# Start-up phase in natural node order: contiguous x and adjacency loads, permutation moved to the table stores and set gathers, deeper adjacency prefetch, and separate output views for the final stores

A Trainium2 kernel in Tile, reviewed for correctness before it was run.

## The reference

~~~python
import numpy as np
import jax
import jax.numpy as jnp
def _softmax(x, axis=-1):
    return jax.nn.softmax(x, axis=axis)
def _gelu(x):
    return jax.nn.gelu(x, approximate=True)
def _silu(x):
    return jax.nn.silu(x)
def _sigmoid(x):
    return jax.nn.sigmoid(x)
def _layernorm(x, axis=-1, eps=1e-5):
    m = jnp.mean(x, axis=axis, keepdims=True)
    v = jnp.var(x, axis=axis, keepdims=True)
    return (x - m) / jnp.sqrt(v + eps)
def _scatter_add(tgt, idx, src, axis=0):
    return tgt.at[idx].add(src)
def _segment_sum(src, seg, n):
    return jax.ops.segment_sum(src, seg, n)
kernel_name = 'mk_adj_resnorm_d1_adj_64_67bb22'
def setup_inputs(seed: int = 0):
    np.random.seed(seed)
    _w = jnp.asarray
    def _rec_inputs():
        import jax
        import jax.numpy as jnp
        _gk = jax.random.key(seed)
        x = -0.000929 + 1 * jax.random.normal(jax.random.fold_in(_gk, 1), (8, 2048, 64), jnp.float32)
        _w = (1.0 + jnp.arange(2048, dtype=jnp.float32)) ** -0.5
        _w = _w / _w.mean()
        _pij = jnp.clip(0.00390625 * _w[:, None] * _w[None, :], 0.0, 1.0)
        _a = jax.random.uniform(jax.random.fold_in(_gk, 2), (2048, 2048)) < _pij
        adj = _a.astype(jnp.int32)
        return x, adj
    x, adj = _rec_inputs()
    def _L0_gnn_setup():
        import jax, jax.numpy as jnp
        import numpy as np
        NEG = -1e+16
        LN_EPS = 1e-05
        def _gat_layer(h, mask, b):
            scores = jnp.einsum('...nd,...md->...nm', h, h)
            scores = jnp.where(mask, scores, NEG)
            attn = jax.nn.softmax(scores, axis=-1)
            return jnp.einsum('...nm,...md->...nd', attn, h) + b
        key = jax.random.key(seed)
        ks = jax.random.split(key, 6)
        B, N, C, H, D = (8, 2048, 64, 4, 64)
        x = jax.random.normal(ks[0], (B, N, C), dtype=jnp.float32)
        graph = jax.random.randint(ks[1], (N, N), 0, 2, dtype=jnp.int32)
        bnd_h = float(np.sqrt(6.0 / (C + D)))
        Wh = jax.random.uniform(ks[2], (H, D, C), jnp.float32, -bnd_h, bnd_h)
        bh = jnp.zeros((H, D), jnp.float32)
        bnd_o = float(np.sqrt(6.0 / (H * D + D)))
        Wo = jax.random.uniform(ks[3], (D, H * D), jnp.float32, -bnd_o, bnd_o)
        bo = jnp.zeros((D,), jnp.float32)
        gamma = jnp.ones((D,), jnp.float32)
        beta = jnp.zeros((D,), jnp.float32)
        return {'x': x, 'graph': graph, 'Wh': Wh, 'bh': bh, 'Wo': Wo, 'bo': bo, 'gamma': gamma, 'beta': beta}
    _L0_gnn_all = _L0_gnn_setup()
    _L0_gnn_in = {k: v for k, v in _L0_gnn_all.items() if k in ('Wh', 'bh', 'Wo', 'bo', 'gamma', 'beta', )}
    del _L0_gnn_all
    return {
        "x": x,
        "adj": adj,
        "L0_gnn_Wh": _L0_gnn_in["Wh"],
        "L0_gnn_bh": _L0_gnn_in["bh"],
        "L0_gnn_Wo": _L0_gnn_in["Wo"],
        "L0_gnn_bo": _L0_gnn_in["bo"],
        "L0_gnn_gamma": _L0_gnn_in["gamma"],
        "L0_gnn_beta": _L0_gnn_in["beta"],
    }
def reference(x, adj, L0_gnn_Wh, L0_gnn_bh, L0_gnn_Wo, L0_gnn_bo, L0_gnn_gamma, L0_gnn_beta):
    import jax
    import jax.numpy as jnp
    def _L0_gnn_ref(x, graph, Wh, bh, Wo, bo, gamma, beta):
        import jax, jax.numpy as jnp
        import numpy as np
        NEG = -1e+16
        LN_EPS = 1e-05
        def _gat_layer(h, mask, b):
            scores = jnp.einsum('...nd,...md->...nm', h, h)
            scores = jnp.where(mask, scores, NEG)
            attn = jax.nn.softmax(scores, axis=-1)
            return jnp.einsum('...nm,...md->...nd', attn, h) + b
        B, N, C = x.shape
        H, D, _ = Wh.shape
        mask = graph + jnp.eye(N, dtype=graph.dtype) > 0
        h = jnp.einsum('bnc,hdc->bhnd', x, Wh)
        out_h = _gat_layer(h, mask[None, None], bh[None, :, None, :])
        cat = jnp.transpose(out_h, (0, 2, 1, 3)).reshape(B, N, H * D)
        z = jax.nn.leaky_relu(cat, negative_slope=0.2)
        h2 = jnp.einsum('bnk,dk->bnd', z, Wo)
        out2 = _gat_layer(h2, mask[None], bo)
        z2 = jax.nn.leaky_relu(out2, negative_slope=0.2)
        mu = jnp.mean(z2, axis=-1, keepdims=True)
        var = jnp.mean(jnp.square(z2 - mu), axis=-1, keepdims=True)
        out = (z2 - mu) * jax.lax.rsqrt(var + LN_EPS) * gamma + beta
        return out
    x = _layernorm(x + _L0_gnn_ref(x, adj, L0_gnn_Wh, L0_gnn_bh, L0_gnn_Wo, L0_gnn_bo, L0_gnn_gamma, L0_gnn_beta), axis=-1)
    return x
~~~

## The kernel before

This version passed the check below.

Parts that the change does not touch are left out, as marked.

~~~python
from contextlib import ExitStack
import math
import ml_dtypes
import numpy as np
import concourse.bass as bass
import concourse.tile as tile
from concourse import mybir
from concourse.masks import make_identity
from concourse._compat import with_exitstack
F32 = mybir.dt.float32
I32 = mybir.dt.int32
BF16 = mybir.dt.bfloat16
U8 = mybir.dt.uint8
U16 = mybir.dt.uint16
AF = mybir.ActivationFunctionType
OP = mybir.AluOpType
AX = mybir.AxisListType
NEG = -1e16
EPS = 1e-5
SLOPE = 0.2
FMAX = 3.4028234663852886e38
HUB = 64
SET = 16
SPLIT = 64
ROT = ((12, 44, 56, 20, 60, 4, 28, 36, 32, 40, 36, 48, 48, 28, 4, 56),
       (20, 12, 0, 28, 16, 44, 44, 44, 36, 8, 8, 52, 52, 32, 20, 36))
PATTERN = 0x38000000
SHIFT1 = 78.0
SHIFT2 = 62.0
LOG_TOP = 83.0
LOG_LOW = -63.0
@with_exitstack
def general_kernel(ctx: ExitStack, tc: tile.TileContext, x, adj, Wh, bh, Wo, bo, gamma, beta, out):
    nc = tc.nc
    B, N, C = x.shape
    H, D, _ = Wh.shape
    P = 128
    NB = N // P
    GI = 2
    GR = GI * P
    NG = NB // GI
    HP = H // 2
    HALF = N // 2
    const = ctx.enter_context(tc.tile_pool(name="const", bufs=1))
    big = ctx.enter_context(tc.tile_pool(name="big", bufs=1))
    epool = ctx.enter_context(tc.tile_pool(name="epool", bufs=4 * GI))
    work = ctx.enter_context(tc.tile_pool(name="work", bufs=1))
    small = ctx.enter_context(tc.tile_pool(name="small", bufs=8))
    psum = ctx.enter_context(tc.tile_pool(name="psum", bufs=2, space=bass.MemoryType.PSUM))
    def slot(dtype, name):
        return epool.tile([P, N], dtype, tag="e", name=name)
    def bank(name):
        return psum.tile([P, 512], F32, tag="t", name=name)
    turn = [0]
    def evacuate(dst, src):
        turn[0] += 1
        if turn[0] % 2:
# ... lines 58 to 60 left out
    ident = const.tile([P, P], F32, name="ident")
    make_identity(nc, ident)
    whT = const.tile([P, H * D], F32, name="whT")
    woT = const.tile([P, HP, D], F32, name="woT")
    bh2 = const.tile([P, HP], F32, name="bh2")
    bo2 = const.tile([P, 1], F32, name="bo2")
    gam = const.tile([P, D], F32, name="gam")
    bet = const.tile([P, D], F32, name="bet")
    mhalf = const.tile([P, 2 * GI], F32, name="mhalf")
    nc.gpsimd.memset(mhalf, -0.5)
    xT = {}
    def load_x(bp):
        st = slot(F32, f"x{bp}").rearrange("p (c b d) -> p c b d", b=2, d=C)
        for b2 in range(2):
            nc.sync.dma_start(out=st[:, :, b2, :], in_=x[2 * bp + b2].rearrange("(c p) d -> p c d", p=P))
        return st
    def transpose_x(bp, st):
        xT[bp] = big.tile([P, N], F32, tag="xT", name=f"xT{bp}", bufs=2)
# ... lines 79 to 103 left out
    hNs = [big.tile([P, NB, 3, D], F32, name=f"hN{k}") for k in range(2)]
    h2N = big.tile([P, NB, 3, D], F32, name="h2N")
    h2T = big.tile([P, N], F32, name="h2T")
# ... lines 107 to 109 left out
    def load_mask(r):
# ... lines 111 to 114 left out
        bias[r] = const.tile([P, N], BF16, name=f"bias{r}")
        nc.gpsimd.tensor_scalar(bias[r], st, 0.0, NEG, OP.is_le, OP.mult)
    class Unit:
# ... lines 118 to 121 left out
        def prepare(self):
# ... lines 123 to 130 left out
            self.hT = big.tile([P, N], F32, tag="hT", name=f"hT{n}")
# ... lines 132 to 145 left out
        def scores(self, g, step):
# ... lines 147 to 149 left out
            if half == 0:
                if r not in bias:
                    load_mask(r)
                for j in range(2):
                    self.E[g, i, j] = (slot(F32, f"e{n}_{g}_{i}_{j}"),
                                       small.tile([P, 2], F32, tag="mx", name=f"mx{n}_{g}_{i}_{j}"))
            ps = [psum.tile([P, HALF], F32, tag="s", name=f"s{n}_{g}_{step}_{j}") for j in range(2)]
# ... lines 157 to 171 left out
        def values(self, g, between):
            n = self.n
            O = [psum.tile([P, GR], F32, tag=f"o{j}", name=f"o{n}_{g}_{j}", bufs=1) for j in range(2)]
            def turned(m):
# ... lines 176 to 180 left out
                t = work.tile([P, 512], F32, tag="et", name=f"et{n}_{g}_{m}", bufs=2)
# ... lines 182 to 201 left out
            rz = work.tile([P, GR], F32, tag="rz", name=f"rz{n}_{g}")
            z = work.tile([P, GR], F32, tag="z", name=f"z{n}_{g}")
# ... lines 204 to 228 left out
        def finish(self, g, z):
# ... lines 230 to 236 left out
            y = work.tile([P, K, D], F32, tag="y", name=f"y{n}_{g}", bufs=2)
            def norm(src, tag):
                st = small.tile([P, 4, K], F32, tag="st", name=f"st{n}_{g}_{tag}", bufs=2)
                sq = work.tile([P, K, D], F32, tag="rz", name=f"sq{n}_{g}_{tag}")
# ... lines 241 to 294 left out
    rest()
def member(k, s, ns):
    late = s >= SPLIT
    n = np.where(late, ns - SPLIT, SPLIT)
# ... lines 299 to 301 left out
def fast_kernel(ctx: ExitStack, tc: tile.TileContext, x, adj, Wh, bh, Wo, bo, gamma, beta, out, flag):
    nc = tc.nc
    B, N, C = x.shape
    H, D, _ = Wh.shape
    P = 128
    NB = N // P
    Q = B // 2
    HP = H // 2
    K1 = D + 1
    PW = 2 * K1
    ROW = Q * PW
    PO = 2 * (D + 1)
    NS = (N - HUB) // SET
    NG = NS // 2
    M = SET * H
    GM = 2 * Q * SET
    SEG, KEEP = 8, 32
    S10 = P // SET
    FIRST = 8 * S10
    NR = (NS + FIRST - 1) // FIRST
    HALFN = N // 2
    NHB = (NS + S10 - 1) // S10
    LINKED = float(np.array([PATTERN + N], np.int32).view(np.float32)[0])
    assert NS * SET == N - HUB and NS % 4 == 0 and M == HUB == 64 and GM == P
    assert NR == 2 and len(ROT[0]) == len(ROT[1]) == SET and SPLIT == FIRST
    ks = np.arange(SET)
    node_at = np.concatenate([np.arange(HUB)] + [member(k, np.arange(NS), NS) for k in range(SET)])
    assert sorted(node_at) == list(range(N)) and all(node_at[HUB::4] % 4 == 0)
    cuts = [0] + [p for p in range(1, N) if node_at[p] != node_at[p - 1] + 1] + [N]
    def spans(p0, n):
        for a, b in zip(cuts, cuts[1:]):
            lo, hi = max(a, p0), min(b, p0 + n)
            if lo < hi:
                yield lo, int(node_at[lo]), hi - lo
    row_sets = np.minimum(np.arange(NHB)[None, :] * S10 + np.arange(S10)[:, None], NS - 1)
    rows_of = np.stack([member(k, row_sets, NS) for k in range(SET)]).reshape(P, NHB)
    quads_of = np.full((P, (NS + 7) // 8, 2), B * N // 4, np.int32)
    for v in range((NS + 7) // 8):
        for t in range(4):
            for a in range(2):
                if 8 * v + 4 * a >= NS:
                    continue
                for f in range(2):
                    b = 2 * (t % 2) + t // 2 + 4 * f
                    quads_of[t * 32 + a * SET + ks, v, f] = (b * N + member(ks, np.int64(8 * v + 4 * a), NS)) // 4
    position = np.argsort(node_at)
    own_bits = np.zeros((NR, P, N // 2), np.int64)
    for r in range(NR):
        for p in range(P):
            h, s = p // 32 % 2, FIRST * r + p // 64 * 32 + p % 32
            own_bits[r, p] = position[h::2]
            for k in range(SET if s < NS else 0):
                m = int(member(k, np.int64(s), NS))
                if m % 2 == h:
                    own_bits[r, p, m // 2] += N << k
    w = SEG // 2
    own_bits = own_bits.reshape(NR, P, N // 2 // w, w).transpose(0, 1, 3, 2).reshape(NR, P, N // 2)
    powers_of = np.zeros((SET, S10, 4, 4, S10), np.float32)
    for k in range(SET):
        for i in range(S10):
            powers_of[k, i, np.arange(4), np.arange(4), i] = 1 << k
    powers_in = nc.inline_tensor(powers_of.reshape(P, P).astype(ml_dtypes.bfloat16), name="powers_in")
    rows_in = nc.inline_tensor(np.ascontiguousarray(rows_of, np.int32), name="rows_in")
    quads_in = nc.inline_tensor(np.ascontiguousarray(quads_of.reshape(P, -1), np.int32), name="quads_in")
    own_in = nc.inline_tensor(np.ascontiguousarray(own_bits, np.int32), name="own_in")
# ... lines 367 to 370 left out
    const = ctx.enter_context(tc.tile_pool(name="const", bufs=1))
    dram = ctx.enter_context(tc.tile_pool(name="scratch", bufs=1, space=bass.MemoryType.DRAM))
    stage = ExitStack()
    early = stage.enter_context(tc.tile_pool(name="early", bufs=1))
    ROWS = 10
    rowp = stage.enter_context(tc.tile_pool(name="rowp", bufs=ROWS))
    work = stage.enter_context(tc.tile_pool(name="work", bufs=2))
    begin = ExitStack()
    psum = begin.enter_context(tc.tile_pool(name="psum", bufs=2, space=bass.MemoryType.PSUM))
    def two(name, tag="s", **kw):
        return psum.tile([P, 2, 512], F32, tag=tag, name=name, **kw)
    def half(k):
        return slice(k * 64, (k + 1) * 64)
    def rows_tile(name):
        return rowp.tile([P, Q, PW], F32, tag="rows", name=name)
# ... lines 386 to 388 left out
    ident = const.tile([P, P], F32, name="ident")
    make_identity(nc, ident)
    identb = const.tile([P, P], BF16, name="identb")
    nc.vector.tensor_copy(identb, ident)
    share = [const.tile([P, n], F32, name=f"share{k}") for k, n in enumerate([HALFN, HALFN, HALFN, 512, 512, HALFN])]
    wnat = share[3][:, :H * C].rearrange("p (h c) -> p h c", h=H)
    whT = early.tile([P, H * D], F32, name="whT")
    gram = early.tile([P, H, P], F32, name="gram")
    wos = share[3][:D, H * C:H * C + H * D]
    woT = early.tile([P, HP, D], F32, name="woT")
    bhp = early.tile([P, HP], F32, name="bhp")
    bob = early.tile([P, 2, D], F32, name="bob")
    gam = const.tile([P, D], F32, name="gam")
    bet = const.tile([P, D], F32, name="bet")
    table1 = dram.tile([N, ROW], F32, name="table1")
    table2 = dram.tile([N, ROW], F32, name="table2")
    NV = (NS + 7) // 8
    rall = const.tile([P, NG + 2, 8], F32, name="rall")
    rall2 = const.tile([P, NV + 1, 8], F32, name="rall2")
    xT = early.tile([P, Q, N], F32, name="xT")
    own = const.tile([P, Q, NS * SET], F32, name="own")
    ownh = const.tile([P, 2, 2 * HUB], F32, name="ownh")
    keysi = const.tile([P, NS], I32, name="keysi")
    index = const.tile([P, NS], I32, name="index")
    mask = const.tile([P, NS, M], U8, name="mask")
    maskh = const.tile([P, NB, HUB * H], U8, name="maskh")
    maskt = const.tile([P, NHB, HUB], U8, name="maskt")
    es = [early.tile([P, 16 * M], F32, name=f"e{k}") for k in range(2)]
    rowts = [early.tile([P, PW], F32, name=f"rowt{k}") for k in range(4)]
    over = const.tile([P, 12], F32, name="over")
    shifts = const.tile([P, 4], F32, name="shifts")
    ones = const.tile([P, 1], F32, name="ones")
    bits = const.tile([P, SET], I32, name="bits")
    rows_at = const.tile([P, NHB], I32, name="rows_at")
    quads_at = const.tile([P, quads_of.shape[1] * 2], I32, name="quads_at")
    xrow = {}
    def start_x(i):
        t = xrow[i] = rows_tile(f"x{i}")
        nc.vector.memset(t[:, :, 0:PW:PW - 1], 1.0)
    def load_x(i):
        t = xrow[i]
        for p in range(2):
            for at, node, n in spans(i * P, P):
                (nc.scalar if i < 3 else nc.sync).dma_start(
                    out=t[at - i * P:at - i * P + n, :, 1 + p * D:1 + (p + 1) * D],
                    in_=x[p::2, node:node + n, :].rearrange("q n c -> n q c"))
    def save_x(i):
        nc.sync.dma_start(out=table1[i * P:(i + 1) * P, :], in_=xrow[i].rearrange("n q c -> n (q c)"))
    NCH = HALFN
    in_round = [min(FIRST, NS - FIRST * r) for r in range(NR)]
    pieces = list(range(NHB))
    for i in range(ROWS):
        start_x(i)
    nc.gpsimd.dma_start(out=rows_at, in_=rows_in.ap())
    load_x(0)
    hubraw = [e.bitcast(I32)[:HUB] for e in es]
    for r in range(2):
        nc.sync.dma_start(out=wnat[half(r)], in_=Wh.rearrange("h d c -> d h c"))
    for k in range(2):
        nc.sync.dma_start(out=hubraw[k], in_=adj[0:HUB, k * NCH:(k + 1) * NCH])
    nc.sync.dma_start(out=wos, in_=Wo)
    load_x(1)
    with nc.allow_non_contiguous_dma(reason="a few hundred bytes of parameters"):
        nc.gpsimd.dma_start(out=bhp, in_=bh.rearrange("(q e) d -> (e d) q", e=2))
    for k in range(2):
        nc.gpsimd.dma_start(out=bob[:, k, :], in_=bo.partition_broadcast(P))
    nc.gpsimd.dma_start(out=gam, in_=gamma.partition_broadcast(P))
    nc.gpsimd.dma_start(out=bet, in_=beta.partition_broadcast(P))
    nc.gpsimd.memset(shifts[:, 0:1], -SHIFT1)
    nc.gpsimd.memset(shifts[:, 1:2], -SHIFT2)
    nc.gpsimd.memset(shifts[:, 3:4], 255.0)
    nc.gpsimd.memset(gram, 0.0)
    powers = early.tile([P, P], BF16, name="powers")
    lift_by = early.tile([P, 32], BF16, name="lift_by")
    lift_to = early.tile([P, 512], BF16, name="lift_to")
    def make_powers():
        nc.gpsimd.dma_start(out=powers, in_=powers_in.ap())
        nc.gpsimd.memset(lift_by, 65536.0)
        nc.gpsimd.memset(lift_by[0:1], 8 * 65536.0)
        nc.gpsimd.memset(lift_to, 1.0)
    def weights():
# ... lines 470 to 475 left out
                                 start=True, stop=True)
        for r in range(2):
            nc.vector.tensor_copy(gram[half(r), :, half(r)], pw[half(r), r, :H * D].rearrange("c (h e) -> c h e", h=H))
            nc.scalar.copy(whT[half(r), :], pw[half(r), r, H * D:])
        po = two("po")
        for hp in range(HP):
            nc.tensor.matmul(po[:, 0, hp * D:(hp + 1) * D], wos[:, hp * P:(hp + 1) * P], ident[:D, :D], start=True, stop=True)
        nc.vector.tensor_copy(woT.rearrange("p q d -> p (q d)"), po[:, 0, :HP * D])
# ... lines 484 to 486 left out
    def leaky(cat, n, name):
        z = work.tile([P, HP, 2, n], F32, tag="z", name=name, bufs=3)
        for hp in range(HP):
            nc.scalar.activation(z[:, hp], cat[:, :, hp * n:(hp + 1) * n], AF.Identity, bias=bhp[:, hp:hp + 1], scale=1.0)
        return z
    def leak(z):
        f = z.rearrange("p q s n -> p (q s n)")
        nc.vector.scalar_tensor_tensor(f, f, SLOPE, f, OP.mult, OP.max)
    def project(ot, cat, n):
        for hp in range(HP):
# ... lines 497 to 501 left out
    spare = own.bitcast(BF16).rearrange("p q n -> p (q n)")
    hubm = spare[:HUB, :N]
    hubs = spare[:HUB, N:N + NS * SET]
    raws = [own.bitcast(I32).rearrange("p q n -> p (q n)")[:, k * N:(k + 1) * N] for k in (1, 2)]
    HW = HUB * H
    HV = HW // 4
    def hub_links():
        for at, node, n in spans(0, N):
            for k in range(2):
                lo, hi = max(node, k * NCH), min(node + n, (k + 1) * NCH)
                if lo < hi:
                    nc.vector.tensor_scalar(hubm[:, at + lo - node:at + hi - node], hubraw[k][:, lo - k * NCH:hi - k * NCH],
                                            1.0, 0.0, OP.min, OP.max)
        nc.vector.tensor_tensor(hubm[:, :HUB], hubm[:, :HUB], identb[:HUB, :HUB], OP.max)
    def hub_mask():
        pm = two("pm")
        for m in range(NB):
            nc.tensor.matmul(pm[:, m // 8, (m % 8) * HUB:(m % 8 + 1) * HUB], hubm[:, m * P:(m + 1) * P],
                             identb[:HUB, :HUB], start=True, stop=True)
        for k in range(2):
            dst = maskh[:, k * 8:(k + 1) * 8, :].rearrange("p m (n h) -> p (m n) h", h=H)
            src = pm[:, k, :8 * HUB].unsqueeze(2).to_broadcast([P, 8 * HUB, H])
            if k == 0:
                nc.vector.tensor_scalar(dst, src, 0.0, 255.0, OP.is_equal, OP.mult)
            else:
                nc.scalar.activation(dst, src, AF.Identity, bias=shifts[:, 3:4], scale=-255.0)
    def hub_sets(b):
        return b * S10, min(S10, NS - b * S10)
    def hub_by_sets(c):
        k = slice(c * SET // 4, (c + 1) * SET // 4)
        nc.scalar.copy(hubs.rearrange("n (s k) -> n s k", k=SET)[:, :, k],
                       hubm[:, HUB:].rearrange("n (k s) -> n s k", s=NS)[:, :, k])
    def hub_mask_sets():
        pm = two("pms")
        for b in range(NHB):
            s0, ns = hub_sets(b)
            nc.tensor.matmul(pm[:ns * SET, b // 8, b % 8 * HUB:(b % 8 + 1) * HUB],
                             hubs[:, s0 * SET:(s0 + ns) * SET], identb[:HUB, :HUB], start=True, stop=True)
        for b0, n in ((0, 8), (8, NHB - 9), (NHB - 1, 1)):
            np_ = hub_sets(b0)[1] * SET
            nc.vector.tensor_scalar(maskt[:np_, b0:b0 + n, :].rearrange("p b n -> p (b n)"),
                                    pm[:np_, b0 // 8, b0 % 8 * HUB:(b0 % 8 + n) * HUB], 0.0, 255.0, OP.is_equal, OP.mult)
    yh = share[5].rearrange("p (t n) -> p t n", t=2)
    def hub_columns():
        py = two("pyh")
        for t in range(2):
            for h in range(H):
                nc.tensor.matmul(py[:, t, h * 2 * HUB:(h + 1) * 2 * HUB], gram[:, h, :],
                                 xT[:, 2 * t:2 * t + 2, :HUB], start=True, stop=True)
            nc.vector.tensor_copy(yh[:, t, :].rearrange("p (n h) -> p n h", h=H),
                                  py[:, t, :H * 2 * HUB].rearrange("p (h n) -> p n h", h=H))
    def turn_x(i):
        tp = two(f"px{i}")
        turn(tp[:, 0, :], xrow[i])
        nc.scalar.copy(xT[:, :, i * P:(i + 1) * P], tp[:, 0, :].rearrange("c (q n) -> c q n", q=Q))
    def hub_scores(i, t):
        sp = two(f"sh{i}_{t}")
# ... lines 559 to 588 left out
    def hub_later(t, new):
        n = 2 * HUB
        osb = hub_osb[t]
        def turn_back():
# ... lines 593 to 596 left out
            ot = held["oth", t] = work.tile([P, H, n], F32, tag="ot", name=f"otbh{t}")
            nc.scalar.copy(ot.rearrange("c h (w n) -> c h w n", w=8),
                           pt.rearrange("c (w n) -> c w n", w=8)[:, :, :HV].rearrange("c w (n h) -> c h w n", h=H))
        def through_heads():
            cat = new(f"cath{t}", "C")
            project(held.pop(("oth", t)), cat, n)
            z = held["zh", t] = leaky(cat, n, f"zh{t}")
            leak(z)
        def to_table():
            z = held.pop(("zh", t))
            ph = new(f"hh{t}", "S")
            for p in range(2):
# ... lines 609 to 613 left out
            r = rowts[t]
            nc.vector.tensor_tensor(r[:n, 1:1 + P], ph[:n, 1, :P], bob[:n].rearrange("n p d -> n (p d)"), OP.add)
            dst = table2[:HUB, :].rearrange("n (q c) -> q n c", q=Q)
            for k in range(2):
                nc.sync.dma_start(out=dst[2 * t + k], in_=r[k * HUB:(k + 1) * HUB])
        return [turn_back, through_heads, to_table]
    hub_osb = {}
    keys = share[:2]
    cand = share[4][:, :SEG * KEEP]
    best = share[4][:, SEG * KEEP:SEG * KEEP + P]
    ahead = {}
    def load_adj(b):
        raw = raws[b % len(raws)]
        nc.gpsimd.indirect_dma_start(out=raw, out_offset=None, in_=adj,
                                     in_offset=bass.IndirectOffsetOnAxis(ap=rows_at[:, b:b + 1], axis=0))
        a = ahead[b] = early.tile([P, 2, HALFN], BF16, tag="a", name=f"a{b}", bufs=5)
        nc.gpsimd.tensor_scalar(a, raw.rearrange("p (c h) -> p h c", h=2), 1.0, 0.0, OP.min, OP.max)
    def make_keys(r, t3, new):
        blocks = range(8 * r + 4 * t3, min(8 * r + 4 * t3 + 4, NHB))
        pk = new(f"pk{r}_{t3}")
        for b in range(2):
# ... lines 635 to 637 left out
            for i, t in enumerate(blocks):
                for h in range(2):
                    c = (2 * t3 + h) * 32
                    nc.tensor.matmul(pk[c:c + 32, b, :], powers[:, i * 32:(i + 1) * 32], ahead[t][:, h, b * 512:(b + 1) * 512],
                                     start=False, stop=(t == blocks[-1]), tile_position=(0, c))
        part = slice(2 * t3 * 32, (2 * t3 + 2) * 32)
        w = SEG // 2
        kv = keys[r].bitcast(I32)[part].rearrange("p (j q) -> p j q", j=w)
        nc.vector.scalar_tensor_tensor(kv, pk[part].rearrange("p b c -> p (b c)").bitcast(I32).rearrange("p (q j) -> p j q", j=w),
                                       11, kv, OP.logical_shift_left, OP.bitwise_or)
    def pick(r):
        kv = keys[r].rearrange("p (j q) -> p j q", j=SEG // 2)
        ns = SEG // 2
        todo = []
        def top(src, dst, last):
            def job():
                nc.vector.max(out=dst, in_=src)
                if not last:
                    nc.vector.match_replace(out=src, in_to_replace=dst, in_values=src, imm_value=-1.0)
            return job
        def rest_of():
# ... lines 659 to 674 left out
        def slots():
# ... lines 676 to 679 left out
            t = work.tile([P, 8, SET], I32, tag="member", name=f"spare{r}").rearrange("p s k -> p (s k)")
# ... lines 681 to 686 left out
        def members(a, b):
            def job():
                w = b - a
                t = work.tile([P, 8, SET], I32, tag="member", name=f"member{a}")
# ... lines 691 to 695 left out
            return job
        for a in range(s0, s0 + n_r, 8):
            todo.append(members(a, min(a + 8, s0 + n_r)))
            todo[-1].later = a >= 16
        return todo
    rows = {}
    held = {}
    LEAD = 9
    RING = 4 * LEAD
# ... lines 705 to 708 left out
    def gather(table, s, layer, new):
        t = rows[layer, s] = new(f"g{layer}_{s}")
        bound = {} if layer == 2 and place(s) < RING else dict(bounds_check=N - 1, oob_is_err=False)
        nc.gpsimd.indirect_dma_start(out=t.rearrange("n q c -> n (q c)"), out_offset=None, in_=table,
                                     in_offset=bass.IndirectOffsetOnAxis(ap=index[:, s:s + 1], axis=0), **bound)
    def own_rows(m):
        s0, w = quad(m)
        t = held["x", m] = work.tile([P, 2 * GM], F32, tag="xo", name=f"xo{m}", bufs=2)
        src = xT[:, :, HUB:].rearrange("c q (k s) -> c s q k", s=NS)[:, s0:s0 + w]
        nc.gpsimd.tensor_copy(t[:, :w * Q * SET].rearrange("c (s q k) -> c s q k", s=w, q=Q), src)
    def columns(g, cat):
        n = quad(g // 2)[1] * Q * SET
        for k in range(2):
            nc.tensor.matmul(cat[:, k, :n], gram[:, g % 2 * 2 + k, :], held["x", g // 2][:, :n], start=True, stop=True)
    def keep_columns(g, cat):
        n = quad(g // 2)[1] * Q * SET
        if g % 2 == 0:
            held["y", g // 2] = work.tile([P, 2 * GM, H], F32, tag="yg", name=f"y{g // 2}", bufs=2)
        nc.scalar.copy(held["y", g // 2][:, :n, g % 2 * 2:g % 2 * 2 + 2], cat[:, :, :n].rearrange("p a n -> p n a"))
    def scores(g, sp):
        xt = held.pop(("T", 1, g)).rearrange("c j (q n) -> c j q n", q=Q)
        y = held["y", g // 2][:, g % 2 * GM:(g % 2 + 1) * GM, :].rearrange("p n h -> p (n h)")
        for j in range(2):
# ... lines 732 to 742 left out
    def lift(g):
        e = es[g % 2]
        nc.scalar.activation(e[:, :16 * M], e[:, :16 * M], AF.Exp, bias=shifts[:, 0:1], scale=1.0)
    OQ = 256
    def values(g, op):
# ... lines 748 to 755 left out
    def invert(g, op):
        v = op.rearrange("a j (k c) -> a (j k) c", k=2)[:, :, :2 * (D + 2)].rearrange("a w (s c) -> a w s c", s=2)
        osb = held["o", g] = work.tile([P, 4, 2, D], F32, tag="osb", name=f"osb{g}")
# ... lines 759 to 768 left out
    def keep_values(g, op):
        ot = held["ot", g] = work.tile([P, H, GM], F32, tag="ot", name=f"otb{g}")
        nc.scalar.copy(ot.rearrange("c h (w m) -> c h w m", w=4),
                       turned(op).rearrange("c w (m h) -> c h w m", h=H))
    def second_maps(g, ph):
        z = held.pop(("z", g))
        for hp in range(HP):
            for p in range(2):
                src = z[:, hp].rearrange("k s (w v n) -> k v s w n", w=4, v=2)[:, p]
                dst = ph[half(p), :].rearrange("k (w s n) -> k s w n", w=4, s=2)
                nc.tensor.matmul(dst, woT[:, hp, :], src, start=(hp == 0), stop=(hp == HP - 1))
    def keep_own(g, ph):
        t = held["own", g] = work.tile([P, GM], F32, tag="own", name=f"own{g}")
# ... lines 782 to 784 left out
    def second_rows(g, pr):
        nc.tensor.transpose(pr, held.pop(("own", g)), ident)
    def keep_rows(g, pr):
        r = rowts[g % 4]
        nc.vector.tensor_tensor(r[:GM, 1:1 + P], pr, bob[:GM].rearrange("n p d -> n (p d)"), OP.add)
        dst = table2[HUB:, :].rearrange("(n s) (q c) -> s q n c", s=NS, q=Q)
        for j in range(2):
            (nc.scalar if j and g >= NG - 2 else nc.sync).dma_start(out=dst[set0(g) + j], in_=r[j * Q * SET:(j + 1) * Q * SET])
    xbs = [early.tile([P, 8, D], F32, name="xb"), share[5][:, :8 * D].rearrange("p (b d) -> p b d", b=8)]
    table3 = dram.tile([NV + 1, P, 8 * D], F32, name="table3")
    x_quads = x.rearrange("b (g n) c -> (b g) (n c)", n=4)
    out_quads = out.rearrange("b (g n) c -> (b g) (n c)", n=4)
    def quad_index(v, f):
        return bass.IndirectOffsetOnAxis(ap=quads_at[:, 2 * v + f:2 * v + f + 1], axis=0)
    def load_own(v):
        t = xbs[v % len(xbs)]
        if v == NV:
            for p in range(2):
                nc.sync.dma_start(out=t[half(p), :Q], in_=x[p::2, :HUB, :].rearrange("q n c -> n q c"))
            return
        for f in range(2):
            nc.gpsimd.indirect_dma_start(out=t[:, 4 * f:4 * f + 4].rearrange("p w d -> p (w d)"), out_offset=None, in_=x_quads,
                                         in_offset=quad_index(v, f), bounds_check=B * N // 4 - 1, oob_is_err=False)
    def add_beta(v):
        t = xbs[v % len(xbs)]
        nc.vector.tensor_tensor(t, t, bet.unsqueeze(1).to_broadcast([P, 8, D]), OP.add)
        nc.sync.dma_start(out=table3[v], in_=t.rearrange("p b d -> p (b d)"))
    todo = {}
    def more(n):
        for _ in range(n):
            if pieces:
                load_adj(pieces.pop(0))
    more(1)
    make_powers()
    nc.gpsimd.memset(over, 0.0)
    nc.gpsimd.memset(cand, 0.0)
    more(1)
    hub_links()
    weights()
    turn_x(0)
    hub_mask()
    hub_columns()
    load_x(2)
    load_x(3)
    picks = []
    def some(n):
        for _ in range(n):
            if picks:
                picks.pop(0)()
    def turns():
        return bool(picks) and getattr(picks[0], "turns", False)
    pend = None
    saved = 0
    for i in range(NB):
        if ROWS <= i + 4 < NB:
            start_x(i + 4)
        if i + 4 < NB:
            load_x(i + 4)
        more(1 if i < 10 or i >= 12 else 0)
        if i in (0, 9):
            nc.sync.dma_start(out=keys[i // 9].bitcast(I32), in_=own_in.ap()[i // 9])
        for _ in range(0 if i < 3 else 1 if i < 8 else 2):
            if saved <= i:
                save_x(saved)
                saved += 1
        if i == 9:
            nc.sync.dma_start(out=quads_at, in_=quads_in.ap())
            nc.gpsimd.memset(rall[:, NG:, :], 1.0)
            nc.gpsimd.memset(rall2, 1.0)
            for k in range(SET):
                nc.gpsimd.memset(bits[:, k:k + 1], N << k)
            nc.gpsimd.memset(shifts[:, 2:3], EPS)
            nc.gpsimd.memset(ones, 1.0)
            for t in rowts + xbs[:1]:
                nc.gpsimd.memset(t, 1.0)
        for t in range(2):
# ... lines 861 to 863 left out
            if pend:
                hub_values(*pend)
            pend = i, t
            if t == 1 and i in (3, 7):
                make_keys(0, (i - 3) // 4, two)
                if i == 7:
                    picks = pick(0)
# ... lines 871 to 889 left out
    LOOK = 5
    for g in range(LOOK - 2):
        for j in range(2):
            gather(table1, 2 * g + j, 1, rows_tile)
    for t in range(2):
        hub_end(t)
    begin.close()
    psumk = ctx.enter_context(tc.tile_pool(name="psumk", bufs=1, space=bass.MemoryType.PSUM))
    bank = [psumk.tile([P, 512], F32, name=f"bank{k}") for k in range(2)]
    begin = ExitStack()
    psum1 = begin.enter_context(tc.tile_pool(name="psum1", reuse_waits="tile", bufs=1, space=bass.MemoryType.PSUM))
    def one(name, tag):
        return psum1.tile([P, 2, 512], F32, tag=tag, name=name)
    def late_two(name):
        return one(name, "S")
    NU = (NS + 3) // 4
# ... lines 906 to 983 left out
    for i in range(-3, NG + 3):
# ... lines 985 to 997 left out
        if 0 <= i + 2 < NG:
            t = held["T", 1, i + 2] = work.tile([P, 2, 512], F32, tag="xTg", name=f"xTg{i + 2}", bufs=3)
# ... lines 1000 to 1069 left out
    late = ctx.enter_context(tc.tile_pool(name="late", reuse_waits="tile", bufs=2))
    psum2 = ctx.enter_context(tc.tile_pool(name="psum2", reuse_waits="tile", bufs=1, space=bass.MemoryType.PSUM))
    def bank2(name, tag, bufs=1):
        return psum2.tile([P, 2, 512], F32, tag=tag, name=name, bufs=bufs)
    xts = [late.tile([P, 2, 512], F32, name=f"xts{k}", bufs=1) for k in range(4)]
    hrows = [late.tile([P, Q, PW], F32, name=f"hrows{k}", bufs=1) for k in range(6)]
    rowt2 = [late.tile([P, Q, PW], F32, name=f"rows2_{k}", bufs=1) for k in range(RING)]
    turned_e = psum2.tile([P, 512], F32, name="turned_e", bufs=1)
    def bank1(name):
        return psum2.tile([P, 512], F32, tag="T", name=name, bufs=3)
# ... lines 1080 to 1088 left out
    def scores2(u):
# ... lines 1090 to 1096 left out
        e = held["E", u] = late.tile([P, 4, P], F32, tag="eT", name=f"eT{u}", bufs=2)
# ... lines 1098 to 1105 left out
    def keep_scores(u, a):
# ... lines 1107 to 1109 left out
        nc.vector.tensor_tensor(es2[a][:, :, :w, a * SET:(a + 1) * SET], te.rearrange("p k (b n) -> p b k n", n=16)[:, :, :w, :SET],
                                on.unsqueeze(1).to_broadcast([P, 2 * Q, w, SET]), OP.mult)
    def values2(op, sets, e, a, more):
        for k, s in enumerate(sets):
            rw = rows.pop((2, s))
# ... lines 1115 to 1124 left out
    def norm(name, i, vals, dens, nb, store):
        y = late.tile([P, 8, D], F32, tag="y", name=f"y_{name}", bufs=6)[:, :nb]
        st = late.tile([P, 2, 8], F32, tag="st", name=f"st_{name}", bufs=6)[:, :, :nb]
        xr = late.tile([P, 8, D], F32, tag="xr", name=f"xr_{name}", bufs=3)
# ... lines 1129 to 1147 left out
        def centre(k):
            def square():
                sqs[k] = late.tile([P, 8, D], F32, tag="sq", name=f"sq{k}_{name}", bufs=4)[:, :nb]
                nc.scalar.square(flat(sqs[k]), flat(y))
            def job():
                nc.vector.scalar_tensor_tensor(y, col(st[:, k, :]), -1.0 / D, y, OP.mult, OP.add)
                acts.append(square)
            return job
        def var(k):
            def root():
                v = roots[k]
                nc.scalar.activation(v, v, AF.Ln, bias=shifts[:, 2:3], scale=1.0 / D)
                nc.scalar.activation(v, v, AF.Exp, scale=-0.5)
            def job():
                roots[k] = late.tile([P, 8], F32, tag="var", name=f"var{k}_{name}", bufs=6)[:, :nb]
                nc.vector.tensor_reduce(roots[k], sqs.pop(k), AX.X, OP.add)
                acts.append(root)
            return job
        def scale(k):
            nc.vector.tensor_tensor(y, y, col(roots[k]), OP.mult)
        def again():
            scale(0)
            nc.vector.tensor_tensor(y, y, row(gam), OP.mult)
            nc.vector.tensor_tensor(y, y, xr[:, :nb], OP.add)
        def end():
# ... lines 1173 to 1176 left out
    def norm_sets(v, op):
        w = min(4, NS - 8 * v)
        def store(y):
            for f in range(2):
                nc.gpsimd.indirect_dma_start(out=out_quads, out_offset=quad_index(v, f), in_=y[:, 4 * f:4 * f + 4].rearrange("p w d -> p (w d)"),
                                             in_offset=None, bounds_check=B * N // 4 - 1, oob_is_err=False)
        view = op[:, :, :4 * W2].rearrange("p f (w c) -> p f w c", w=4)[:, :, :w]
        return norm(f"s{v}", v, view[:, :, :, 1:1 + D], view, 2 * w, store)
    def norm_hub(op):
        def store(y):
            for p in range(2):
                nc.sync.dma_start(out=out[p::2, :HUB, :].rearrange("q n c -> n q c"), in_=y[half(p)])
        view = op[:, :4 * W2].rearrange("p (q c) -> p q c", q=Q)
        return norm("h", NV, view[:, :, 1:1 + D], view, Q, store)
    jobs = {}
    def spread(u, parts, ahead=True):
        for k, part in enumerate(parts):
            for t in range(2):
                at = jobs.setdefault((u + k, t), [])
                if k == 0 and ahead:
                    at[:0] = part[t]
                else:
                    at.extend(part[t])
    def work_on(u, t):
        for job in jobs.pop((u, t), ()):
            job()
    def turn2(u, part):
        for s in part:
# ... lines 1205 to 1207 left out
            turn(tp, rows[2, s])
            nc.scalar.copy(xts[pair(s) % 4][:, s % 2, :], tp)
    tot = late.tile([P, 8], F32, name="tot", bufs=1)
    def range_of(k, r):
        f = r.rearrange("p g k -> p (g k)")
        nc.vector.tensor_reduce(tot[:, 2 * k:2 * k + 1], f, AX.X, OP.add)
        nc.vector.tensor_reduce(tot[:, 2 * k + 1:2 * k + 2], f, AX.X, OP.min)
        nc.vector.tensor_scalar(tot[:, 2 * k:2 * k + 1], tot[:, 2 * k:2 * k + 1], math.exp(-LOG_LOW), None, OP.is_lt)
        nc.vector.tensor_scalar(tot[:, 2 * k + 1:2 * k + 2], tot[:, 2 * k + 1:2 * k + 2], math.exp(-LOG_TOP), None, OP.is_gt)
# ... lines 1217 to 1219 left out
    def in_limits():
# ... lines 1221 to 1223 left out
        fl = late.tile([1, 1], I32, name="fl", bufs=1)
# ... lines 1225 to 1279 left out
def gat_kernel(tc: tile.TileContext, x, adj, Wh, bh, Wo, bo, gamma, beta, out):
    nc = tc.nc
    with tc.tile_pool(name="flags", bufs=1, space=bass.MemoryType.DRAM) as pool:
        flag = pool.tile([1, 1], I32, name="flag")
# ... lines 1284 to 1288 left out
_INS = ["x", "adj", "L0_gnn_Wh", "L0_gnn_bh", "L0_gnn_Wo", "L0_gnn_bo", "L0_gnn_gamma", "L0_gnn_beta"]
_OUTS = [((8, 2048, 64), "float32")]
def kernel(**inputs):
# ... lines 1292 to 1298 left out
    for name in _INS:
        a = _np.ascontiguousarray(inputs[name])
        arrays[f"in_{name}_dram"] = a
        args.append(nc.dram_tensor(f"in_{name}_dram", a.shape, _mybir.dt.from_np(a.dtype), kind="ExternalInput").ap())
    for i, (shape, dtype) in enumerate(_OUTS):
        dt = _mybir.dt.from_np(_np.dtype(dtype))
        args.append(nc.dram_tensor(f"out_{i}_dram", shape, dt, kind="ExternalOutput").ap())
# ... lines 1306 to 1311 left out
~~~

## The change

The x rows are now loaded, and the hub adjacency rows clipped, in node order, so each x tile takes two large DMAs and clipping the hub rows two Vector instructions. The set permutation is applied where it is needed: when rows are stored to `table1`, in `hub_by_sets`, and in `own_rows`. Adjacency rows are fetched two blocks ahead through a third raw buffer, and start-up work is reordered so that the first matmuls begin sooner. The final stores write through disjoint views of `out`, so they no longer wait for each other.

~~~diff
--- before.py
+++ after.py
@@ -1,7 +1,8 @@
 from contextlib import ExitStack
 import math
 import ml_dtypes
+import concourse.bass_types as bass_types
 import numpy as np
 import concourse.bass as bass
 import concourse.tile as tile
 from concourse import mybir
@@ -327,13 +328,14 @@
     ks = np.arange(SET)
     node_at = np.concatenate([np.arange(HUB)] + [member(k, np.arange(NS), NS) for k in range(SET)])
     assert sorted(node_at) == list(range(N)) and all(node_at[HUB::4] % 4 == 0)
     cuts = [0] + [p for p in range(1, N) if node_at[p] != node_at[p - 1] + 1] + [N]
-    def spans(p0, n):
+    def spans(n0, n):
         for a, b in zip(cuts, cuts[1:]):
-            lo, hi = max(a, p0), min(b, p0 + n)
+            node = int(node_at[a])
+            lo, hi = max(node, n0), min(node + b - a, n0 + n)
             if lo < hi:
-                yield lo, int(node_at[lo]), hi - lo
+                yield a + lo - node, lo, hi - lo
     row_sets = np.minimum(np.arange(NHB)[None, :] * S10 + np.arange(S10)[:, None], NS - 1)
     rows_of = np.stack([member(k, row_sets, NS) for k in range(SET)]).reshape(P, NHB)
     quads_of = np.full((P, (NS + 7) // 8, 2), B * N // 4, np.int32)
     for v in range((NS + 7) // 8):
@@ -427,38 +429,34 @@
         nc.vector.memset(t[:, :, 0:PW:PW - 1], 1.0)
     def load_x(i):
         t = xrow[i]
         for p in range(2):
-            for at, node, n in spans(i * P, P):
-                (nc.scalar if i < 3 else nc.sync).dma_start(
-                    out=t[at - i * P:at - i * P + n, :, 1 + p * D:1 + (p + 1) * D],
-                    in_=x[p::2, node:node + n, :].rearrange("q n c -> n q c"))
+            (nc.scalar if i == 0 and p else nc.sync).dma_start(
+                out=t[:, :, 1 + p * D:1 + (p + 1) * D], in_=x[p::2, i * P:(i + 1) * P, :].rearrange("q n c -> n q c"))
     def save_x(i):
-        nc.sync.dma_start(out=table1[i * P:(i + 1) * P, :], in_=xrow[i].rearrange("n q c -> n (q c)"))
+        for at, node, n in spans(i * P, P):
+            nc.sync.dma_start(out=table1[at:at + n, :], in_=xrow[i].rearrange("n q c -> n (q c)")[node - i * P:node - i * P + n])
     NCH = HALFN
     in_round = [min(FIRST, NS - FIRST * r) for r in range(NR)]
     pieces = list(range(NHB))
+    nc.gpsimd.dma_start(out=rows_at, in_=rows_in.ap())
     for i in range(ROWS):
         start_x(i)
-    nc.gpsimd.dma_start(out=rows_at, in_=rows_in.ap())
-    load_x(0)
     hubraw = [e.bitcast(I32)[:HUB] for e in es]
     for r in range(2):
         nc.sync.dma_start(out=wnat[half(r)], in_=Wh.rearrange("h d c -> d h c"))
+    load_x(0)
     for k in range(2):
         nc.sync.dma_start(out=hubraw[k], in_=adj[0:HUB, k * NCH:(k + 1) * NCH])
+    load_x(1)
     nc.sync.dma_start(out=wos, in_=Wo)
-    load_x(1)
-    with nc.allow_non_contiguous_dma(reason="a few hundred bytes of parameters"):
-        nc.gpsimd.dma_start(out=bhp, in_=bh.rearrange("(q e) d -> (e d) q", e=2))
-    for k in range(2):
-        nc.gpsimd.dma_start(out=bob[:, k, :], in_=bo.partition_broadcast(P))
-    nc.gpsimd.dma_start(out=gam, in_=gamma.partition_broadcast(P))
-    nc.gpsimd.dma_start(out=bet, in_=beta.partition_broadcast(P))
-    nc.gpsimd.memset(shifts[:, 0:1], -SHIFT1)
-    nc.gpsimd.memset(shifts[:, 1:2], -SHIFT2)
-    nc.gpsimd.memset(shifts[:, 3:4], 255.0)
-    nc.gpsimd.memset(gram, 0.0)
+    def load_parameters():
+        with nc.allow_non_contiguous_dma(reason="a few hundred bytes of parameters"):
+            nc.gpsimd.dma_start(out=bhp, in_=bh.rearrange("(q e) d -> (e d) q", e=2))
+        for k in range(2):
+            nc.gpsimd.dma_start(out=bob[:, k, :], in_=bo.partition_broadcast(P))
+        nc.gpsimd.dma_start(out=gam, in_=gamma.partition_broadcast(P))
+        nc.gpsimd.dma_start(out=bet, in_=beta.partition_broadcast(P))
     powers = early.tile([P, P], BF16, name="powers")
     lift_by = early.tile([P, 32], BF16, name="lift_by")
     lift_to = early.tile([P, 512], BF16, name="lift_to")
     def make_powers():
@@ -475,9 +473,11 @@
                 nc.tensor.matmul(pw[half(r), r, (H + h) * D:(H + h + 1) * D], w, ident[half(r), half(r)],
                                  start=True, stop=True)
         for r in range(2):
             nc.vector.tensor_copy(gram[half(r), :, half(r)], pw[half(r), r, :H * D].rearrange("c (h e) -> c h e", h=H))
+        for r in range(2):
             nc.scalar.copy(whT[half(r), :], pw[half(r), r, H * D:])
+    def weights_out():
         po = two("po")
         for hp in range(HP):
             nc.tensor.matmul(po[:, 0, hp * D:(hp + 1) * D], wos[:, hp * P:(hp + 1) * P], ident[:D, :D], start=True, stop=True)
         nc.vector.tensor_copy(woT.rearrange("p q d -> p (q d)"), po[:, 0, :HP * D])
@@ -502,17 +502,14 @@
     spare = own.bitcast(BF16).rearrange("p q n -> p (q n)")
     hubm = spare[:HUB, :N]
     hubs = spare[:HUB, N:N + NS * SET]
     raws = [own.bitcast(I32).rearrange("p q n -> p (q n)")[:, k * N:(k + 1) * N] for k in (1, 2)]
+    raws.append(early.tile([P, N], I32, name="raw"))
     HW = HUB * H
     HV = HW // 4
     def hub_links():
-        for at, node, n in spans(0, N):
-            for k in range(2):
-                lo, hi = max(node, k * NCH), min(node + n, (k + 1) * NCH)
-                if lo < hi:
-                    nc.vector.tensor_scalar(hubm[:, at + lo - node:at + hi - node], hubraw[k][:, lo - k * NCH:hi - k * NCH],
-                                            1.0, 0.0, OP.min, OP.max)
+        for k in range(2):
+            nc.vector.tensor_scalar(hubm[:, k * NCH:(k + 1) * NCH], hubraw[k], 1.0, 0.0, OP.min, OP.max)
         nc.vector.tensor_tensor(hubm[:, :HUB], hubm[:, :HUB], identb[:HUB, :HUB], OP.max)
     def hub_mask():
         pm = two("pm")
         for m in range(NB):
@@ -527,11 +524,13 @@
                 nc.scalar.activation(dst, src, AF.Identity, bias=shifts[:, 3:4], scale=-255.0)
     def hub_sets(b):
         return b * S10, min(S10, NS - b * S10)
     def hub_by_sets(c):
-        k = slice(c * SET // 4, (c + 1) * SET // 4)
-        nc.scalar.copy(hubs.rearrange("n (s k) -> n s k", k=SET)[:, :, k],
-                       hubm[:, HUB:].rearrange("n (k s) -> n s k", s=NS)[:, :, k])
+        dst = hubs.rearrange("n (s k) -> n s k", k=SET)
+        for k in range(c * SET // 4, (c + 1) * SET // 4):
+            for at, node, n in spans(HUB + k * NS, NS):
+                a = at - HUB - k * NS
+                nc.gpsimd.tensor_copy(dst[:, a:a + n, k], hubm[:, node:node + n])
     def hub_mask_sets():
         pm = two("pms")
         for b in range(NHB):
             s0, ns = hub_sets(b)
@@ -622,13 +621,13 @@
     cand = share[4][:, :SEG * KEEP]
     best = share[4][:, SEG * KEEP:SEG * KEEP + P]
     ahead = {}
     def load_adj(b):
-        raw = raws[b % len(raws)]
-        nc.gpsimd.indirect_dma_start(out=raw, out_offset=None, in_=adj,
+        nc.gpsimd.indirect_dma_start(out=raws[b % len(raws)], out_offset=None, in_=adj,
                                      in_offset=bass.IndirectOffsetOnAxis(ap=rows_at[:, b:b + 1], axis=0))
+    def bits_of(b):
         a = ahead[b] = early.tile([P, 2, HALFN], BF16, tag="a", name=f"a{b}", bufs=5)
-        nc.gpsimd.tensor_scalar(a, raw.rearrange("p (c h) -> p h c", h=2), 1.0, 0.0, OP.min, OP.max)
+        nc.gpsimd.tensor_scalar(a, raws[b % len(raws)].rearrange("p (c h) -> p h c", h=2), 1.0, 0.0, OP.min, OP.max)
     def make_keys(r, t3, new):
         blocks = range(8 * r + 4 * t3, min(8 * r + 4 * t3 + 4, NHB))
         pk = new(f"pk{r}_{t3}")
         for b in range(2):
@@ -713,10 +712,12 @@
                                      in_offset=bass.IndirectOffsetOnAxis(ap=index[:, s:s + 1], axis=0), **bound)
     def own_rows(m):
         s0, w = quad(m)
         t = held["x", m] = work.tile([P, 2 * GM], F32, tag="xo", name=f"xo{m}", bufs=2)
-        src = xT[:, :, HUB:].rearrange("c q (k s) -> c s q k", s=NS)[:, s0:s0 + w]
-        nc.gpsimd.tensor_copy(t[:, :w * Q * SET].rearrange("c (s q k) -> c s q k", s=w, q=Q), src)
+        dst = t[:, :w * Q * SET].rearrange("c (s q k) -> c q s k", s=w, q=Q)
+        for k in range(SET):
+            n0 = int(member(k, np.int64(s0), NS))
+            nc.gpsimd.tensor_copy(dst[:, :, :, k], xT[:, :, n0:n0 + w])
     def columns(g, cat):
         n = quad(g // 2)[1] * Q * SET
         for k in range(2):
             nc.tensor.matmul(cat[:, k, :n], gram[:, g % 2 * 2 + k, :], held["x", g // 2][:, :n], start=True, stop=True)
@@ -792,9 +793,9 @@
             (nc.scalar if j and g >= NG - 2 else nc.sync).dma_start(out=dst[set0(g) + j], in_=r[j * Q * SET:(j + 1) * Q * SET])
     xbs = [early.tile([P, 8, D], F32, name="xb"), share[5][:, :8 * D].rearrange("p (b d) -> p b d", b=8)]
     table3 = dram.tile([NV + 1, P, 8 * D], F32, name="table3")
     x_quads = x.rearrange("b (g n) c -> (b g) (n c)", n=4)
-    out_quads = out.rearrange("b (g n) c -> (b g) (n c)", n=4)
+    out_parts = bass_types.dram_disjoint_views(out, 2 * NV + 1)
     def quad_index(v, f):
         return bass.IndirectOffsetOnAxis(ap=quads_at[:, 2 * v + f:2 * v + f + 1], axis=0)
     def load_own(v):
         t = xbs[v % len(xbs)]
@@ -812,21 +813,30 @@
     todo = {}
     def more(n):
         for _ in range(n):
             if pieces:
-                load_adj(pieces.pop(0))
-    more(1)
+                b = pieces.pop(0)
+                if b + 2 < NHB:
+                    load_adj(b + 2)
+                bits_of(b)
+    load_adj(0)
+    nc.gpsimd.memset(shifts[:, 0:1], -SHIFT1)
+    nc.gpsimd.memset(shifts[:, 1:2], -SHIFT2)
+    nc.gpsimd.memset(shifts[:, 3:4], 255.0)
+    nc.gpsimd.memset(gram, 0.0)
+    load_adj(1)
     make_powers()
     nc.gpsimd.memset(over, 0.0)
     nc.gpsimd.memset(cand, 0.0)
-    more(1)
-    hub_links()
+    load_parameters()
     weights()
     turn_x(0)
+    hub_links()
     hub_mask()
     hub_columns()
     load_x(2)
     load_x(3)
+    more(1)
     picks = []
     def some(n):
         for _ in range(n):
             if picks:
@@ -863,8 +873,10 @@
                 turn_x(i + 1)
             if pend:
                 hub_values(*pend)
             pend = i, t
+            if t == 0 and i == 1:
+                weights_out()
             if t == 1 and i in (3, 7):
                 make_keys(0, (i - 3) // 4, two)
                 if i == 7:
                     picks = pick(0)
@@ -1177,16 +1189,17 @@
     def norm_sets(v, op):
         w = min(4, NS - 8 * v)
         def store(y):
             for f in range(2):
-                nc.gpsimd.indirect_dma_start(out=out_quads, out_offset=quad_index(v, f), in_=y[:, 4 * f:4 * f + 4].rearrange("p w d -> p (w d)"),
+                quads = out_parts[2 * v + f].rearrange("b (g n) c -> (b g) (n c)", n=4)
+                nc.gpsimd.indirect_dma_start(out=quads, out_offset=quad_index(v, f), in_=y[:, 4 * f:4 * f + 4].rearrange("p w d -> p (w d)"),
                                              in_offset=None, bounds_check=B * N // 4 - 1, oob_is_err=False)
         view = op[:, :, :4 * W2].rearrange("p f (w c) -> p f w c", w=4)[:, :, :w]
         return norm(f"s{v}", v, view[:, :, :, 1:1 + D], view, 2 * w, store)
     def norm_hub(op):
         def store(y):
             for p in range(2):
-                nc.sync.dma_start(out=out[p::2, :HUB, :].rearrange("q n c -> n q c"), in_=y[half(p)])
+                nc.sync.dma_start(out=out_parts[2 * NV][p::2, :HUB, :].rearrange("q n c -> n q c"), in_=y[half(p)])
         view = op[:, :4 * W2].rearrange("p (q c) -> p q c", q=Q)
         return norm("h", NV, view[:, :, 1:1 + D], view, Q, store)
     jobs = {}
     def spread(u, parts, ahead=True):
~~~

## The check

The check is the build for the chip, then a run in the instruction-level simulator with its race detector on. The run must end, and the outputs must be finite and agree with the reference within bounds. The ways it can end:

A. it passes
B. a data race: two accesses to the same memory (SBUF, PSUM or DRAM) that nothing orders, a PSUM bank conflict among them
C. a semaphore race: a wait that different increments can meet, or an increment or clear that is not ordered with a wait and can change what the wait sees
D. deadlock or hang: instructions wait on each other for ever, whether the build finds the cycle, the simulator stops, or the run times out
E. NaN or inf turns up in an output or on the way
F. wrong values: finite, but they differ from the reference by more than the check allows
G. a read of memory that was never written or still holds another tile's data, or an access out of bounds
H. the build refuses the kernel: no space, an operand or instruction that the hardware rules do not allow, or a check of the builder such as low-precision accumulation
I. the chip stops the program with an error

## The review, before the run

**Permutation (values).**
- The new `spans(n0, n)` clips each contiguous run in node space and yields `a + lo - node, lo, hi - lo`, which is position, node, length. `save_x` uses it over nodes `i*P..i*P+127`. The 16 calls cover every node, so every `table1` row is written at its position, and `own_bits` and `index` still hold positions.
- `xrow[i]`, `xT` block i, `hubm` and `maskh[:, i]` all moved to node order together. The hub sum over keys does not depend on key order. `xT[:, :, :HUB]` is unchanged because `node_at` begins with `arange(HUB)`.
- `hub_by_sets` asks for nodes `HUB + k*NS .. +NS` and subtracts the same base from the position. This is right only if `member(k, ·)` permutes within stratum k. The body of `member` is partly hidden. The ROT values stay below 64 and 60, the sizes of the two parts of a 124-node stratum, which fits.
- `own_rows` copies `xT[:, :, n0:n0 + w]`, so it needs w consecutive sets to be consecutive nodes. The ROT values, SPLIT=64 and NS-SPLIT=60 are all multiples of 4, so an aligned quad never wraps. `quads_of` already relies on this. Both sides of the copy have shape [c, q, s].

**Raw buffers.**
- `hubm` takes bytes 0–4095 of `own`, `hubs` 4096–8063, and `raws[0:2]` 8192–24575. None overlap, and the third raw is its own tile.
- `load_adj(3)` reuses `raws[0]` after `bits_of(0)` in program order, so Tile orders that WAR.
- `rows_at` is loaded before `load_adj(0)`. All 128 index rows are valid, so each raw is fully written.

**Piece count.**
- Before: the shown calls of `more(1)` make 2 + 10 + 4 = 16. Now the shown calls make 1 + 10 + 4 = 15.
- `make_keys(0, 0)` at i=3 has blocks 0–4 and `make_keys(0, 1)` at i=7 has 0–8, so round 0 is covered.
- `load_adj(15)` is issued at b=13, but `bits_of(15)` needs one more call. `make_keys(1, 1)` indexes `ahead[15]`, so a call must sit in the unshown lines. The `if pieces` guard shows that surplus calls are expected. `make_keys(1, 0)` must also come no earlier than i=12.

**Slots and PSUM.**
- `a` has 5 slots. At i=3 only a0–a4 exist, one fewer than before, so slot pressure falls.
- `weights_out` takes one `two` slot at i=1, t=0. The matmuls write it and the `woT` copy evacuates it, with no dependence on a later tile. `woT` is first read in the later `to_table`.
- `es` holds `hubraw` until `hub_links`, which is still traced before any hub scores.

**SBUF space.** `raw` adds 8 KiB per partition to `early`. By visible tiles, const is about 71.5 KB, early 79.2 KB, rowp 20.8 KB and work 38.9 KB. That is about 210.4 KB against about 212,800 bytes usable (roughly 224 KiB less the 16 KiB descriptor scratch, per the Trainium skill's SBUF page). Hidden tiles must stay under about 2.4 KB. The share buffers make that plausible, but it is tight.

**Output views.** Store (v, f) covers four batches and sets 8v..8v+7. Padding entries index B*N/4 and are dropped by `bounds_check`. The hub store covers nodes 0–63. All 33 parts are truly disjoint in address, so losing the order between them is sound. The fallback kernel also writes `out`, but it should not run for these inputs.

**Start-up order.** `gram` and `shifts` memsets precede `weights()` and `hub_mask()`. The parameter loads precede `leaky` and `bob`. `table1` gathers come after the last `save_x` and are tracked through the DRAM tile.

**Engines.** `hub_by_sets` moves from ScalarE to GpSimd. All its operands are in SBUF, and each core reads and writes its own partitions.

**Least trusted:** the `more` count together with the SBUF total, followed by the race detector's view of `dram_disjoint_views`. The re-ordering itself closes.

A 0.66, B 0.08, C 0.01, D 0.03, E 0.01, F 0.06, G 0.03, H 0.11, I 0.01

Forecast: A

## The result

The version passed the check. It also gave the right result on a Trainium2 chip.

## Why

The pass rests on six places, and most of them close from the printed lines.

**Node order against position order.** `xT`, `xrow`, `hubm` and `maskh` now all follow node order, while `table1` rows stay at positions. `save_x` bridges the two: `spans` clips each run in node space and yields `a + lo - node, lo, hi - lo`. The source slice `[node - i * P:node - i * P + n]` is counted in nodes and the destination `table1[at:at + n, :]` in positions. The saves run one per trip for i = 3 to 7, then up to two, and reach tile 15 at i = 15. All of them precede the first `gather(table1, ...)` shown. Storing at `table1[node:node + n]` instead would have left finite rows in the wrong places; that variant was not run.

**`own_rows`.** It takes `xT[:, :, n0:n0 + w]`, so the w sets of a quad must be w consecutive nodes. SPLIT is 64, the second part has 60 sets, and every ROT value is a multiple of 4, so an aligned quad does not wrap if `member` rotates each part by its ROT value. The assert `all(node_at[HUB::4] % 4 == 0)` checks the start of each quad. Under the same reading of `member`, a ROT value such as 13 would have failed that assert.

**The raw buffers.** `raws` are fixed views chosen by `b % len(raws)`, not rotating tiles. `more` issues `load_adj(b + 2)` before `bits_of(b)`. At that moment blocks b, b+1 and b+2 must all be distinct, and with three buffers they are. The buffer of b+2 last held block b-1, which `bits_of(b - 1)` read in the previous call. Without `raws.append(...)`, `load_adj(b + 2)` would precede `bits_of(b)` on the same buffer in code order. Tile would keep that order, so the bits would come from the wrong rows with no race reported. That variant was not run.

The two older buffers lie in `own` at bytes 8192 to 24575. `hubm` and `hubs` end at byte 8064, so the adjacency loads issued before `hub_links`, as two already were before the change, touch other bytes.

**The output views.** Splitting `out` into `2 * NV + 1` views removes the order between the final stores, so safety rests on addresses alone. For each f, `b = 2 * (t % 2) + t // 2 + 4 * f` gives four batches. Each v has its own sets, eight except for the last v, which has four, and the hub store writes nodes 0 to 63. Padding lanes hold `B * N // 4`, one past the bound, and are dropped. The race detector accepted this. If padding lanes had held a valid index, two unordered stores could have met on one row.

**Moved work.** `weights_out` at i = 1 takes one `two` buffer and depends on nothing later. It lengthens the life of `wos` in `share[3]`. The shown uses of the share buffers put keys, candidates, `yh` and the second `xbs` buffer in other members.

**Space.** The visible tiles come to 210,412 bytes per partition, 8,192 of them from the new `raw`. The build accepted the kernel, so the rest fitted.

**Not settled.** The body of `member` is left out. So is the sixteenth call of `more`: the shown calls make 15. Since `make_keys(1, 1)`, whose call is also left out, looks up `ahead[15]`, the clean build points to a further call in the lines left out. The definition of `dram_disjoint_views` is not shown, and neither is the order between those views and a fallback run that also writes `out`. Nothing shown says that a fallback run took place.

## On a chip

A simulator pass leaves open whether the unordered output stores and the prefetched adjacency loads behave the same under real DMA timing; the run on a Trainium2 chip gave the right result, which is evidence for that run and the inputs used, not for every timing. That DMAs are not ordered against each other without a completion wait rests on the Trainium skill's page "DMA: Bandwidth & Descriptors", and that the stores through the views share no address rests on `quads_of` and the hub store's slice in the code.

## The review in hindsight

The forecast was right. The deciding steps were the reading of `spans` as clipping in node space and the address argument that "All 33 parts are truly disjoint in address, so losing the order between them is sound."

On the raw buffers the review checked one instance, "`load_adj(3)` reuses `raws[0]` after `bits_of(0)` in program order". It did not state the general condition, that a lookahead of two needs three buffers because the load is traced before the read of the current block.

It also passed over the longer life of `wos` in `share[3]`, which `weights_out` now reads at i = 1. The shown uses of `share` make that harmless.

The SBUF estimate and the count of 15 calls were worked with real numbers, and the open remainder was named as such.

## What to carry to other kernels

When a layout permutation moves from the load to a later step, list every reader of the buffer and mark each index as old order or new order; the helper that yields both must be used the right way round at each site. When prefetch runs k blocks ahead over fixed views and the load is traced before the read of the current block, count that k + 1 buffers exist, because ordering in program order does not protect data that the program itself overwrites too early. When one tensor is split into views to drop waits, prove from the index tables that no two stores share an address, padding lanes included.
